# A change to a kernel

A Trainium2 kernel in raw Bass. Each change is traced through the code before it is run; then its result is given, and at the end why.

## The inputs

The reference program's inputs, by name, type and shape:

~~~text
x: float32 [8, 512, 256]
ctx_1024: float32 [8, 1024, 256]
mask_BxSxS2_bk0: bool [8, 512, 1024]
L0_xattn_w_q: float32 [256, 256]
L0_xattn_w_k: float32 [256, 256]
L0_xattn_w_v: float32 [256, 256]
L0_xattn_w_o: float32 [256, 256]
L0_ffn_w_router: float32 [256]
L0_ffn_W_qkv: float32 [768, 256]
L0_ffn_W_out: float32 [256, 256]
L0_ffn_g1: float32 [256]
L0_ffn_g2: float32 [256]
L0_ffn_W1: float32 [682, 256]
L0_ffn_W2: float32 [682, 256]
L0_ffn_W3: float32 [256, 682]
~~~

## The kernel

This version passes the check below. Parts that the changes do not touch are left out, as marked.

~~~python
from contextlib import ExitStack
import concourse.bass as bass
from concourse import mybir
P = 128
B = 8
S = 512
SK = 1024
D = 256
H = 16
HD = D // H
KC = D // P
QT = S // P
KT = SK // P
M2 = 2
H8 = H // M2
G = 4
HG = H // G
# ... lines 18 to 23 left out
ROW_MASK = NPAIR * HD
ROW_MAX = ROW_MASK + 1
ROWS = ROW_MAX + 3
CAP = 128
DFF = 682
FT = 6
# ... lines 30 to 40 left out
def take(eng, sem, n=1):
    eng.wait_ge(sem, n)
    eng.sem_inc(sem, -n)
def program(nc, io, out):
    dram = lambda name, shape, dt: nc.dram_tensor(name, shape, dt, kind="Internal").ap()
    ks_dram = dram("ks_scratch", (B, M2, ROWS, H8, SK), BF16)
    qs_dram = dram("qs_scratch", (B, M2, ROWS, H8, S), BF16)
    v_dram = dram("v_scratch", (B, SK, D), F32)
    mask_dram = dram("mask_scratch", (B, S, SK), BF16)
    with ExitStack() as top:
        sb = lambda name, shape, dt=F32: top.enter_context(nc.sbuf_tensor(name, shape, dt))
        bank = [top.enter_context(nc.psum_tensor(f"bank{i}", [P, 512], F32)) for i in range(4, 8)]
# ... lines 53 to 60 left out
def project_phase(nc, top, io, ks_dram, qs_dram, v_dram, banks, ident, flags, flags_i):
    with ExitStack() as ctx:
        sb = lambda name, shape, dt=F32: ctx.enter_context(nc.sbuf_tensor(name, shape, dt))
        sem = lambda name: top.enter_context(nc.semaphore(name))
        wq, wk, wv = (sb(n, [P, KC, D]) for n in ("wq_sb", "wk_sb", "wv_sb"))
        x_sb = [sb(f"x_in{i}", [P, QT, D]) for i in range(2)]
# ... lines 67 to 132 left out
            def load(b, i):
                take(sp, x_free)
                sp.dma_start(x_sb[i][:], io["x"][b].rearrange("(t p) d -> p t d", p=P)).then_inc(x_in[i], 16)
                take(sp, mask_free)
                sp.dma_start(mask_u8[i][:], io["mask"][b].rearrange("(t p) k -> p t k", p=P)).then_inc(mask_in[i], 16)
                take(sp, ctx_free)
                sp.dma_start(ctx_sb[i][:], io["ctxT"][b].rearrange("(c p) k -> p c k", p=P)).then_inc(ctx_in[i], 16)
            def store(b):
                for m in range(M2):
                    take(sp, parts_ready[m], 3)
                    for parts, dst, runs in ((parts_q[m], qs_dram, Q_RUNS), (parts_k[m], ks_dram, K_RUNS)):
                        blocks = dst[b, m, 0:ROW_MASK].rearrange("(r d) h k -> (d h) r k", d=HD)
                        for j, r0, n, step in runs:
                            src = parts[:, j, :].unsqueeze(1)
                            sp.dma_start(blocks[:, r0:r0 + (n - 1) * step + 1:step, :],
                                         src.broadcast_to([P, n, src.shape[2]])).then_inc(parts_stored[m], 16)
                take(sp, v_sb_ready)
                sp.dma_start(v_dram[b].rearrange("(t p) n -> p t n", p=P), v_sb[:]).then_inc(v_stored, 16)
                take(sp, rows_ready)
                for m in range(M2):
                    sp.dma_start(ks_dram[b, m, ROW_MASK], k_row[0:1, :].unsqueeze(1).broadcast_to([1, H8, SK])
                                 ).then_inc(rows_stored, 16)
                    sp.dma_start(qs_dram[b, m, ROW_MASK], nf_row[0:1, :].unsqueeze(1).broadcast_to([1, H8, S])
                                 ).then_inc(rows_stored, 16)
# ... lines 157 to 314 left out
        def _(pe):
# ... lines 316 to 320 left out
            with pe.Fori(0, B // 2) as bb:
                for i in range(2):
# ... lines 323 to 351 left out
                    for n in range(2):
                        dst = use_bank(f"c{n}")
# ... lines 354 to 367 left out
            nc.tensor.transpose(banks[7][0:1, 0:B * M2], bound[:], ident[0:B * M2, 0:B * M2]).then_inc(bound_t_ready, 1)
def maximum_phase(nc, top, io, ks_dram, qs_dram, mask_dram, pair_bank, bank, ident, flags_i):
    with ExitStack() as ctx:
        sb = lambda name, shape, dt=F32: ctx.enter_context(nc.sbuf_tensor(name, shape, dt))
        sem = lambda name: top.enter_context(nc.semaphore(name))
        ks = sb("max_ks", [P, H8, SK], BF16)
        qs = sb("max_qs", [P, H8, S], BF16)
        mask_u8 = sb("max_mask_in", [P, QT, SK], U8)
        mask_bf = sb("max_mask_bf", [P, QT, SK], BF16)
        mask_fix = sb("max_mask_fix", [P, QT, SK], BF16)
# ... lines 378 to 382 left out
        parts = sb("max_parts", [H8, 3, S], BF16)
# ... lines 384 to 392 left out
        def _(sp):
            general = sp.value_load(flags_i[0:1, 0:1], min_val=0, max_val=1)
            with sp.If(general == 1):
                with sp.Fori(0, B) as b:
                    sp.dma_start(mask_u8[:], io["mask"][b].rearrange("(t p) k -> p t k", p=P)).then_inc(mask_in, 16)
                    take(sp, mask_done)
                    sp.dma_start(mask_dram[b].rearrange("(t p) k -> p t k", p=P), mask_fix[:]).then_inc(mask_stored, 16)
                    for m in range(M2):
                        sp.dma_start(ks[0:ROW_MAX], ks_dram[b, m, 0:ROW_MAX]).then_inc(qk_in, 16)
                        sp.dma_start(qs[0:ROW_MAX], qs_dram[b, m, 0:ROW_MAX]).then_inc(qk_in, 16)
# ... lines 403 to 408 left out
        def _(dve):
            general = dve.value_load(flags_i[0:1, 0:1], min_val=0, max_val=1)
            with dve.If(general == 1):
                nc.vector.tensor_scalar(lower[:], ident[:], -BIG, None, ALU.mult).then_inc(lower_ready, 1)
                dve.sem_inc(s_read[0], 1)
                dve.sem_inc(s_read[1], 1)
                with dve.Fori(0, B) as b:
# ... lines 416 to 425 left out
                    dve.sem_inc(mask_ready, 1)
# ... lines 427 to 445 left out
        def _(pe):
            general = pe.value_load(flags_i[0:1, 0:1], min_val=0, max_val=1)
# ... lines 448 to 468 left out
def main_phase(nc, top, io, out, ks_dram, qs_dram, v_dram, mask_dram, pair_bank, bank, ident, flags_i):
    o_bank, misc = bank[0:2], bank[2:4]
    with ExitStack() as ctx:
        sb = lambda name, shape, dt=F32: ctx.enter_context(nc.sbuf_tensor(name, shape, dt))
        sem = lambda name: top.enter_context(nc.semaphore(name))
        ks = sb("ks", [P, G, HG, SK], BF16)
        qs = sb("qs", [P, G, HG, S], BF16)
        v_in_sb = [sb(f"v_in_sb{i}", [P, KT, HG * HD]) for i in range(2)]
        va = sb("va", [P, KT, G, HG, 32])
        probs = [sb(f"probs{i}", [P, HG, S]) for i in range(2)]
        mask_fix = sb("mask_fix", [P, QT, SK], BF16)
# ... lines 480 to 482 left out
        o_t = sb("o_t", [P, G, S])
        wo = sb("wo", [P, G, D])
        wqkv = sb("wqkv", [P, KC, 3 * D])
        wout = sb("wout", [P, KC, D])
        w1, w2 = (sb(n, [P, KC, FT * P]) for n in ("w1", "w2"))
        w3 = sb("w3", [P, FT, D])
        wr_b, g1_b, g2_b = (sb(n, [P, D]) for n in ("wr_b", "g1_b", "g2_b"))
        iota_r = sb("iota_r", [P, CAP])
        before = sb("before", [P, QT, S], BF16)
# ... lines 492 to 500 stand in the diff
        veps = sb("veps2", [P, QT])
# ... lines 502 to 516 stand in the diff
        k_block = sb("k_block", [P, M2, H8, CAP])
        p_t = k_block[:].rearrange("p m h k -> p (m h) k")
        sc = sb("sc", [P, H, CAP])
        s_max = sb("s_max", [P, H])
        s_den = sb("s_den", [P, H])
        o_s = sb("o_s", [P, D])
# ... lines 523 to 529 stand in the diff
        rows_set, group_in = sem("rows_set"), [sem(f"group_in{g}") for g in range(G)]
        group_free, v_in, v_in_free = sem("group_free"), [sem(f"v_in{i}") for i in range(2)], sem("v_in_free")
        va_ready, va_free = sem("va_ready"), sem("va_free")
        maskfix_in, maskfix_free = sem("maskfix_in"), sem("maskfix_free")
        s_ready, s_read = [sem(f"s_ready{i}") for i in range(2)], [sem(f"s_read{i}") for i in range(2)]
        o_ready, o_free, ot_ready, ot_free = sem("o_ready"), sem("o_free"), sem("ot_ready"), sem("ot_free")
        misc_free = [sem(f"misc_free{i}") for i in range(2)]
# ... lines 537 to 543 stand in the diff
        qv_ready, k_ready, qv_sb, kb_ready = sem("qv_ready"), sem("k_ready"), sem("qv_sb"), sem("kb_ready")
# ... lines 545 to 550 stand in the diff
        out_ready, out_stored = sem("out_ready"), sem("out_stored")
        block = ctx.enter_context(nc.Block())
        N_W = 4 + 1 + 1 + 1 + 1 + 2 + 3
        @block.sync
        def _(sp):
            general = sp.value_load(flags_i[0:1, 0:1], min_val=0, max_val=1)
            take(sp, w_zero)
            wo_rows = io["woT"].rearrange("(g j d) n -> j d g n", g=G, j=HG)
            for j in range(HG):
                sp.dma_start(wo[32 * j:32 * j + HD], wo_rows[j]).then_inc(w_in, 16)
            sp.dma_start(wqkv[:], io["wqkvT"].rearrange("(c p) n -> p c n", p=P)).then_inc(w_in, 16)
            sp.dma_start(wout[:], io["woutT"].rearrange("(c p) n -> p c n", p=P)).then_inc(w_in, 16)
            sp.dma_start(w1[:, :, 0:DFF], io["w1T"].rearrange("(c p) n -> p c n", p=P)).then_inc(w_in, 16)
            sp.dma_start(w2[:, :, 0:DFF], io["w2T"].rearrange("(c p) n -> p c n", p=P)).then_inc(w_in, 16)
            full = DFF // P
            sp.dma_start(w3[:, 0:full], io["w3T"][0:full * P].rearrange("(c p) n -> p c n", p=P)).then_inc(w_in, 16)
            sp.dma_start(w3[0:DFF - full * P, full], io["w3T"][full * P:DFF]).then_inc(w_in, 16)
# ... lines 568 to 596 stand in the diff
        @block.gpsimd
        def _(pool):
            nc.gpsimd.memset(wo[:], 0.0)
            for t in (w1, w2, w3):
                nc.gpsimd.memset(t[:], 0.0)
            pool.drain().then_inc(w_zero, 1)
            nc.gpsimd.memset(ks[ROW_MASK:ROWS], 1.0)
# ... lines 604 to 612 left out
            for t in range(QT):
                nc.gpsimd.affine_select(out=before[:, t], in_=before[:, t], compare_op=ALU.is_gt, fill=0.0,
                                        base=t * P, pattern=[[-1, S]], channel_multiplier=1)
            nc.gpsimd.affine_select(out=block_of[:], in_=block_of[:], compare_op=ALU.is_ge, fill=0.0,
                                    base=0, pattern=[[-HD, H8]], channel_multiplier=1)
            nc.gpsimd.affine_select(out=causal[:], in_=causal[:], compare_op=ALU.is_ge, fill=-1e30,
                                    base=0, pattern=[[-1, CAP]], channel_multiplier=1)
            pool.drain()
            nc.gpsimd.affine_select(out=block_of[:], in_=block_of[:], compare_op=ALU.is_gt, fill=0.0,
                                    base=HD, pattern=[[HD, H8]], channel_multiplier=-1)
            pool.drain().then_inc(consts, 1)
            def spread_v(g):
                take(pool, v_in[g % 2], 16)
                take(pool, va_free)
                nc.gpsimd.tensor_copy(va[:, :, g, :, 0:HD], v_in_sb[g % 2][:].rearrange("p t (h d) -> p t h d", h=HG)
                                      ).then_inc(va_ready, 1)
                pool.drain().then_inc(v_in_free, 1)
            def rms(col):
                take(pool, ms_ready)
                nc.gpsimd.tensor_scalar(ms[:, col + 1:col + 2], ms[:, col:col + 1], 1.0 / D, RMS_EPS, ALU.mult, ALU.add)
# ... lines 633 to 662 stand in the diff
                take(act, s_ready[pr])
                nc.scalar.activation(probs[s % 2][:, 2 * pr:2 * pr + 2, :], pair_bank[pr][:], ACT.Exp,
                                     scale=HD ** -0.5).then_inc(s_read[pr], 1)
# ... lines 666 to 673 stand in the diff
                                     ).then_inc(misc_free[1], 1)
# ... lines 675 to 682 stand in the diff
                nc.scalar.activation(sc[:], sc[:], ACT.Exp, scale=HD ** -0.5).then_inc(p_ready, 1)
                act.drain().then_inc(den_ready, 1)
            elif stage.startswith("pT"):
                n = int(stage[2])
                take(act, pT_ready)
                nc.scalar.activation(p_t[:, 4 * n:4 * n + 4, :], misc[n % 2][:].rearrange("p (h k) -> p h k", h=4), ACT.Copy
                                     ).then_inc(misc_free[n % 2], 1)
                if n == 3:
# ... lines 691 to 715 stand in the diff
            dve.sem_inc(group_free, 1)
            dve.sem_inc(va_free, 1)
            nc.vector.tensor_copy(o_sb[:], o_bank[g % 2][:]).then_inc(o_free, 1)
            dve.drain()
            nc.vector.transpose(den[:], o_sb[:])
            dve.drain()
            nc.vector.reciprocal(inv[:], den[:].rearrange("p (c r) -> p c r", r=32)[:, :, HD])
            dve.drain()
            nc.vector.tensor_copy(den[:].rearrange("p (c r) -> p c r", r=32), inv[:].unsqueeze(2).broadcast_to([P, S // 32, 32]))
            dve.drain()
            nc.vector.transpose(den2[:], den[:])
            dve.drain()
            if g == 0:
# ... lines 729 to 735 stand in the diff
            dve.drain()
            if stage == "x1":
# ... lines 738 to 748 stand in the diff
                for t in range(QT):
                    nc.vector.bn_aggr(mv[:, t], stats[:, t])
                dve.drain().then_inc(var2_ready, 1)
            elif stage == "y":
                take(dve, rstd2_ready)
                for t in range(QT):
                    nc.vector.tensor_scalar(y[:, t], x1[:, t], mv[:, t, 0:1], rstd[:, t:t + 1], ALU.subtract, ALU.mult)
                dve.drain().then_inc(y_ready, 1)
                for t in range(QT):
                    nc.vector.scalar_tensor_tensor(out=prod[:], in0=y[:, t], scalar=1.0, in1=wr_b[:], op0=ALU.mult,
                                                   op1=ALU.mult, accum_out=score[:, t:t + 1])
# ... lines 760 to 776 stand in the diff
                nc.vector.tensor_copy(x_sel[:], misc[1][:, 0:D]).then_inc(misc_free[1], 1)
                dve.drain()
                square_sum(dve, x_sel[:], 0)
                take(dve, rms_ready)
                nc.vector.scalar_tensor_tensor(out=hid[:], in0=x_sel[:], scalar=ms[:, 0:1], in1=g1_b[:],
                                               op0=ALU.mult, op1=ALU.mult).then_inc(hid_ready, 1)
# ... lines 783 to 792 stand in the diff
                    take(dve, sc_ready)
                    nc.vector.tensor_tensor(sc[:, 4 * n:4 * n + 4], misc[n % 2][:].rearrange("p (h k) -> p h k", h=4),
                                            causal[:].unsqueeze(1).broadcast_to([P, 4, CAP]), ALU.add
                                            ).then_inc(misc_free[n % 2], 1)
# ... lines 797 to 799 left out
                nc.vector.tensor_tensor(sc[:], sc[:], s_max[:].unsqueeze(2).broadcast_to([P, H, CAP]), ALU.subtract
                                        ).then_inc(scm_ready, 1)
            elif stage == "sum":
                take(dve, den_ready)
# ... lines 804 to 810 stand in the diff
                                        misc[0][:, 0:D].rearrange("p (h d) -> p h d", h=H),
                                        s_den[:].unsqueeze(2).broadcast_to([P, H, HD]), ALU.mult
                                        ).then_inc(misc_free[0], 1)
                dve.drain().then_inc(os_ready, 1)
            elif stage == "hid2":
# ... lines 816 to 859 stand in the diff
            dve.sem_inc(maskfix_free, 1)
            dve.sem_inc(group_free, G)
            dve.sem_inc(va_free, G)
            dve.sem_inc(v_in_free, 2)
            dve.sem_inc(o_free, 2)
            dve.sem_inc(ot_free, 1)
# ... lines 866 to 886 stand in the diff
                take(pe, group_in[g], 32)
            for pr in range(2):
                if s > 0:
                    take(pe, s_read[pr])
# ... lines 891 to 899 left out
                last.then_inc(s_ready[pr], 1)
        def values(pe, s):
# ... lines 902 to 905 left out
            for j in range(HG):
                last = nc.tensor.matmul(o_bank[g % 2][32 * j:32 * j + 32], va[:, t, g, j], probs[s % 2][:, j],
# ... lines 908 to 924 stand in the diff
                pe.sem_inc(maskfix_free, 1)
            values(pe, G * KT - 1)
        def transposes(dst, srcs):
            for n, src in enumerate(srcs):
                last = nc.tensor.transpose(dst[:, n * P:(n + 1) * P], src, ident[:])
            return last
        def product(dst, pairs):
            for n, (a, c) in enumerate(pairs):
# ... lines 933 to 972 stand in the diff
                m = int(stage[2])
                if m == 0:
# ... lines 975 to 980 left out
            elif stage in ("pT0", "pT1"):
                m = int(stage[2])
                if m == 0:
                    take(pe, p_ready)
                for e in range(2):
# ... lines 986 to 1052 stand in the diff
    from concourse import mybir
    from concourse.bass_utils import run_bass_kernel_spmd
    c = np.ascontiguousarray
# ... lines 1056 to 1076 left out
    io = {n: nc.dram_tensor(f"in_{n}", v.shape, mybir.dt.from_np(v.dtype), kind="ExternalInput").ap()
# ... lines 1078 to 1082 left out
~~~

## The check

Each version is built for the chip and then run in the instruction-level simulator with its race detector on. The run must end, and the outputs must be finite and agree with the reference within bounds. A version can fail by a data race, a semaphore race, a deadlock, NaN or inf, wrong values, a read of memory that it has not written, or a refusal by the build. The simulator fills memory that was never written with NaN and refuses most reads of bytes that still belong to an earlier tile.

## Change 1, to the kernel above

~~~diff
--- before.py
+++ after.py
@@ -492,9 +492,9 @@
         block_of = sb("block_of2", [P, H8])
         causal = sb("causal", [P, CAP])
         neg_half = sb("neg_half2", [P, QT])
-        x_sb = sb("x_sb", [P, QT, D])
         x1 = sb("x1", [P, QT, D])
         y = sb("y", [P, QT, D])
+        base = sb("base", [P, QT, D])
         out_sb = sb("out_sb", [P, QT, D])
         stats = sb("stats2", [P, QT, 6])
         mv = sb("mv2", [P, QT, 2])
@@ -502,15 +502,16 @@
         rstd = sb("rstd2", [P, QT])
         prod = sb("prod", [P, D])
         score = sb("score", [P, QT])
+        all_scores = sb("all_scores", [P, S])
         ties = sb("ties", [P, S])
-        ahead = sb("ahead", [P, S])
         rank = sb("rank", [P, QT])
         sel = sb("sel", [P, QT, CAP])
         sel_t = sb("sel_t", [P, S])
         x_sel = sb("x_sel", [P, D])
-        square = sb("square", [P, D])
+        x_keep = sb("x_keep", [P, D])
         ms = sb("ms", [P, 4])
         hid = sb("hid", [P, D])
+        hid2 = sb("hid2", [P, D])
         hid_t = sb("hid_t", [P, KC, CAP])
         q_t = sb("q_t", [P, KC, CAP])
         v_s = sb("v_s", [P, D])
@@ -523,7 +524,8 @@
         os_t = sb("os_t", [P, KC, CAP])
         att = sb("att", [P, D])
         r1 = sb("r1", [P, D])
-        sig = sb("sig", [P, 3 * P])
+        sig = [sb(f"sig{r}", [P, 3 * P]) for r in range(2)]
+        up = [sb(f"up{r}", [P, 3 * P]) for r in range(2)]
         gate = sb("gate", [P, FT, P])
         delta = sb("delta", [P, D])
         w_zero, w_in, consts, lower_set = sem("w_zero"), sem("w2_in"), sem("consts"), sem("lower_set")
@@ -537,7 +539,7 @@
         xres_in, xres_free = sem("xres_in"), sem("xres_free")
         wo_ready, var2_ready, rstd2_ready, y_ready = sem("wo_ready"), sem("var2_ready"), sem("rstd2_ready"), sem("y_ready")
         score_ready, spread_ready, sel_ready = sem("score_ready"), sem("spread_ready"), sem("sel_ready")
-        base_ready = sem("base_ready")
+        base_ready, base_free, all_ready = sem("base_ready"), sem("base_free"), sem("all_ready")
         gather_ready, selT_ready, selT_sb = sem("gather_ready"), sem("selT_ready"), sem("selT_sb")
         ms_ready, rms_ready, hid_ready, hidT_ready, hidT_sb = (
             sem("ms_ready"), sem("rms_ready"), sem("hid_ready"), sem("hidT_ready"), sem("hidT_sb"))
@@ -545,6 +547,7 @@
         sc_ready, scm_ready, p_ready, den_ready = sem("sc_ready"), sem("scm_ready"), sem("p_ready"), sem("p_sum")
         pT_ready, pT_sb, pv_ready, os_ready = sem("pT_ready"), sem("pT_sb"), sem("pv_ready"), sem("os_ready")
         osT_ready, osT_sb, att_ready = sem("osT_ready"), sem("osT_sb"), sem("att_ready")
+        hid2_ready, hid2T_ready, hid2T_sb = sem("hid2_ready"), sem("hid2T_ready"), sem("hid2T_sb")
         u_ready, w_ready, sig_ready, sig_used, gate_ready = (
             sem("u_ready"), sem("w_ready"), sem("sig_ready"), sem("sig_used"), sem("gate_ready"))
         ff_ready, delta_ready, scat_ready = sem("ff_ready"), sem("delta_ready"), sem("scat_ready")
@@ -568,29 +571,39 @@
             for dst, name in ((wr_b, "w_router"), (g1_b, "g1"), (g2_b, "g2")):
                 sp.dma_start(dst[:], io[name].partition_broadcast(P)).then_inc(w_in, 16)
             take(sp, rows_set)
-            def load(b):
-                for g in range(G):
-                    m, h0 = g // (G // M2), (g % (G // M2)) * HG
-                    take(sp, group_free)
-                    sp.dma_start(ks[0:ROW_MAX, g], ks_dram[b, m, 0:ROW_MAX, h0:h0 + HG, :]).then_inc(group_in[g], 16)
-                    sp.dma_start(qs[0:ROWS, g], qs_dram[b, m, :, h0:h0 + HG, :]).then_inc(group_in[g], 16)
-                    if g == G - 1:
-                        with sp.If(general == 1):
-                            take(sp, maskfix_free)
-                            sp.dma_start(mask_fix[:], mask_dram[b].rearrange("(t p) k -> p t k", p=P)).then_inc(maskfix_in, 16)
-                    take(sp, v_in_free)
-                    src = v_dram[b].rearrange("(t p) n -> p t n", p=P)[:, :, g * HG * HD:(g + 1) * HG * HD]
-                    sp.dma_start(v_in_sb[g % 2][:], src).then_inc(v_in[g % 2], 16)
+            def load_group(b, g):
+                m, h0 = g // (G // M2), (g % (G // M2)) * HG
+                take(sp, group_free)
+                sp.dma_start(ks[0:ROW_MAX, g], ks_dram[b, m, 0:ROW_MAX, h0:h0 + HG, :]).then_inc(group_in[g], 16)
+                sp.dma_start(qs[0:ROWS, g], qs_dram[b, m, :, h0:h0 + HG, :]).then_inc(group_in[g], 16)
+                if g == G - 1:
+                    with sp.If(general == 1):
+                        take(sp, maskfix_free)
+                        sp.dma_start(mask_fix[:], mask_dram[b].rearrange("(t p) k -> p t k", p=P)).then_inc(maskfix_in, 16)
+                take(sp, v_in_free)
+                src = v_dram[b].rearrange("(t p) n -> p t n", p=P)[:, :, g * HG * HD:(g + 1) * HG * HD]
+                sp.dma_start(v_in_sb[g % 2][:], src).then_inc(v_in[g % 2], 16)
+            def load_x(b):
                 take(sp, xres_free)
-                sp.dma_start(x_sb[:], io["x"][b].rearrange("(t p) d -> p t d", p=P)).then_inc(xres_in, 16)
+                sp.dma_start(x1[:], io["x"][b].rearrange("(t p) d -> p t d", p=P)).then_inc(xres_in, 16)
             def store(b):
                 take(sp, out_ready)
                 sp.dma_start(out[b].rearrange("(t p) d -> p t d", p=P), out_sb[:]).then_inc(out_stored, 16)
-            load(0)
-            load(1)
-            with sp.Fori(2, B) as b:
-                load(b)
+            for g in range(G):
+                load_group(0, g)
+            for b in range(2):
+                for g in range(G - 1):
+                    load_group(b + 1, g)
+                load_x(b)
+                load_group(b + 1, G - 1)
+            with sp.Fori(2, B - 1) as b:
+                for g in range(G - 1):
+                    load_group(b + 1, g)
                 store(b - 2)
+                load_x(b)
+                load_group(b + 1, G - 1)
+            store(B - 3)
+            load_x(B - 1)
             store(B - 2)
             store(B - 1)
             sp.wait_ge(out_stored, 16)
@@ -633,30 +646,40 @@
                 pool.drain()
                 nc.gpsimd.tensor_tensor(ms[:, col:col + 1], ms[:, col + 1:col + 2], neg_half[:, 0:1], ALU.pow
                                         ).then_inc(rms_ready, 1)
-            def norm_and_base():
+            def norm():
                 take(pool, var2_ready)
                 nc.gpsimd.tensor_scalar(veps[:], mv[:, :, 1], LN_EPS, None, ALU.add)
                 pool.drain()
                 nc.gpsimd.tensor_tensor(rstd[:], veps[:], neg_half[:], ALU.pow).then_inc(rstd2_ready, 1)
+            def make_base():
                 take(pool, y_ready)
-                nc.gpsimd.tensor_tensor(x1[:], x1[:], y[:], ALU.add).then_inc(base_ready, 1)
-            def batch(last):
-                norm_and_base()
-                spread_v(1)
+                take(pool, base_free)
+                nc.gpsimd.tensor_tensor(base[:], x1[:], y[:], ALU.add).then_inc(base_ready, 1)
+                pool.drain().then_inc(xres_free, 1)
+            def batch(first, last):
+                norm()
+                spread_v(3)
                 rms(0)
-                spread_v(2)
-                spread_v(3)
-                rms(2)
+                if not first:
+                    rms(2)
                 if not last:
                     spread_v(0)
+                    spread_v(1)
+                make_base()
+                if not last:
+                    spread_v(2)
             for g in range(G):
                 spread_v(g)
-            spread_v(0)
-            with pool.Fori(1, B - 1) as b:
-                batch(last=False)
-            batch(last=True)
-            norm_and_base()
+            for g in range(G - 1):
+                spread_v(g)
+            batch(first=True, last=False)
+            with pool.Fori(2, B - 1) as b:
+                batch(first=False, last=False)
+            batch(first=False, last=True)
+            norm()
             rms(0)
+            rms(2)
+            make_base()
             rms(2)
         def act_step(act, s):
             for pr in range(2):
@@ -666,8 +689,17 @@
         def act_ffn(act, stage):
             if stage == "selT":
                 take(act, selT_ready)
-                nc.scalar.activation(sel_t[:], misc[0][:], ACT.Copy).then_inc(misc_free[0], 1)
+                nc.scalar.activation(sel_t[:], misc[1][:], ACT.Copy).then_inc(misc_free[1], 1)
                 act.drain().then_inc(selT_sb, 1)
+            elif stage == "spread":
+                take(act, spread_ready)
+                nc.scalar.activation(all_scores[:], misc[1][:], ACT.Copy).then_inc(misc_free[1], 1)
+                act.drain().then_inc(all_ready, 1)
+            elif stage == "hid2T":
+                take(act, hid2T_ready)
+                nc.scalar.activation(hid_t[:], misc[1][:, 0:KC * CAP].rearrange("p (c k) -> p c k", c=KC), ACT.Copy
+                                     ).then_inc(misc_free[1], 1)
+                act.drain().then_inc(hid2T_sb, 1)
             elif stage == "hidT":
                 take(act, hidT_ready)
                 nc.scalar.activation(hid_t[:], misc[1][:, 0:KC * CAP].rearrange("p (c k) -> p c k", c=KC), ACT.Copy
@@ -675,8 +707,8 @@
                 act.drain().then_inc(hidT_sb, 1)
             elif stage == "qv":
                 take(act, qv_ready)
-                nc.scalar.activation(q_t[:], misc[0][:, 0:KC * CAP].rearrange("p (c k) -> p c k", c=KC), ACT.Copy)
-                nc.scalar.activation(v_s[:], misc[0][:, D:2 * D], ACT.Copy).then_inc(misc_free[0], 1)
+                nc.scalar.activation(q_t[:], misc[1][:, 0:KC * CAP].rearrange("p (c k) -> p c k", c=KC), ACT.Copy)
+                nc.scalar.activation(v_s[:], misc[1][:, D:2 * D], ACT.Copy).then_inc(misc_free[1], 1)
                 act.drain().then_inc(qv_sb, 1)
             elif stage == "exp":
                 take(act, scm_ready)
@@ -691,25 +723,38 @@
                     act.drain().then_inc(pT_sb, 1)
             elif stage == "osT":
                 take(act, osT_ready)
-                nc.scalar.activation(os_t[:], misc[1][:, 0:KC * CAP].rearrange("p (c k) -> p c k", c=KC), ACT.Copy
-                                     ).then_inc(misc_free[1], 1)
+                nc.scalar.activation(os_t[:], misc[0][:, 0:KC * CAP].rearrange("p (c k) -> p c k", c=KC), ACT.Copy
+                                     ).then_inc(misc_free[0], 1)
                 act.drain().then_inc(osT_sb, 1)
-            elif stage == "sig":
+            elif stage in ("u0", "u1"):
+                r = int(stage[1])
                 take(act, u_ready)
                 take(act, sig_used)
-                nc.scalar.activation(sig[:], misc[0][:, 0:3 * P], ACT.Exp, scale=-1.0).then_inc(sig_ready, 1)
+                nc.scalar.activation(sig[r][:], misc[0][:, 0:3 * P], ACT.Exp, scale=-1.0)
+                nc.scalar.activation(up[r][:], misc[0][:, 0:3 * P], ACT.Copy).then_inc(misc_free[0], 1)
+            elif stage in ("w0", "w1"):
+                r = int(stage[1])
+                take(act, w_ready)
+                nc.scalar.activation(gate[:, 3 * r:3 * r + 3], misc[1][:, 0:3 * P].rearrange("p (f k) -> p f k", f=3),
+                                     ACT.Copy).then_inc(misc_free[1], 1)
+                act.drain().then_inc(sig_ready, 1)
         @block.scalar
         def _(act):
-            for s in range(G * KT):
-                act_step(act, s)
-            with act.Fori(1, B) as b:
+            def batch(parts):
                 for s in range(G * KT):
                     act_step(act, s)
-                    for stage, at in ACT_SLOT:
-                        if at == s:
+                    for part, stage, at in ACT_SLOT:
+                        if at == s and part in parts:
                             act_ffn(act, stage)
-            for stage, at in ACT_SLOT:
+            batch("")
+            batch("A")
+            with act.Fori(2, B) as b:
+                batch("AB")
+            for part, stage, at in ACT_SLOT:
                 act_ffn(act, stage)
+            for part, stage, at in ACT_SLOT:
+                if part == "B":
+                    act_ffn(act, stage)
         def group_end(dve, g):
             dve.drain()
             take(dve, o_ready)
@@ -729,7 +774,7 @@
                 take(dve, ot_free)
             nc.vector.tensor_tensor(o_t[:, g], o_sb[:], den2[:], ALU.mult).then_inc(ot_ready, 1)
         def square_sum(dve, src, col):
-            nc.vector.scalar_tensor_tensor(out=square[:], in0=src, scalar=1.0, in1=src, op0=ALU.mult, op1=ALU.mult,
+            nc.vector.scalar_tensor_tensor(out=prod[:], in0=src, scalar=1.0, in1=src, op0=ALU.mult, op1=ALU.mult,
                                            accum_out=ms[:, col:col + 1])
             dve.drain().then_inc(ms_ready, 1)
         def dve_ffn(dve, stage):
@@ -738,11 +783,11 @@
                 take(dve, xres_in, 16)
                 for pr in range(2):
                     take(dve, wo_ready)
-                    nc.vector.tensor_tensor(x1[:, 2 * pr:2 * pr + 2], x_sb[:, 2 * pr:2 * pr + 2],
+                    nc.vector.tensor_tensor(x1[:, 2 * pr:2 * pr + 2], x1[:, 2 * pr:2 * pr + 2],
                                             misc[pr][:].rearrange("p (t d) -> p t d", t=2), ALU.add
                                             ).then_inc(misc_free[pr], 1)
-                dve.drain().then_inc(xres_free, 1)
                 dve.sem_inc(ot_free, 1)
+                dve.drain()
                 for t in range(QT):
                     nc.vector.bn_stats(stats[:, t], x1[:, t])
                 dve.drain()
@@ -760,17 +805,16 @@
                     dve.drain()
                 dve.drain().then_inc(score_ready, 1)
             elif stage == "rank":
-                take(dve, spread_ready)
+                take(dve, all_ready)
                 for t in range(QT):
-                    nc.vector.scalar_tensor_tensor(out=ties[:], in0=misc[0][:], scalar=score[:, t:t + 1],
+                    nc.vector.scalar_tensor_tensor(out=ties[:], in0=all_scores[:], scalar=score[:, t:t + 1],
                                                    in1=before[:, t], op0=ALU.is_equal, op1=ALU.mult)
                     dve.drain()
-                    last = nc.vector.scalar_tensor_tensor(out=ahead[:], in0=misc[0][:], scalar=score[:, t:t + 1],
+                    last = nc.vector.scalar_tensor_tensor(out=ties[:], in0=all_scores[:], scalar=score[:, t:t + 1],
                                                           in1=ties[:], op0=ALU.is_gt, op1=ALU.add,
                                                           accum_out=rank[:, t:t + 1])
                     dve.drain()
                     nc.vector.tensor_scalar(sel[:, t], iota_r[:], rank[:, t:t + 1], None, ALU.is_equal)
-                dve.drain().then_inc(misc_free[0], 1)
                 dve.drain().then_inc(sel_ready, 1)
             elif stage == "hid":
                 take(dve, gather_ready)
@@ -783,10 +827,10 @@
             elif stage == "k_block":
                 take(dve, k_ready)
                 for m in range(M2):
-                    src = misc[1][:, m * CAP:(m + 1) * CAP]
+                    src = misc[0][:, m * CAP:(m + 1) * CAP]
                     last = nc.vector.tensor_tensor(k_block[:, m], src.unsqueeze(1).broadcast_to([P, H8, CAP]),
                                                    block_of[:].unsqueeze(2).broadcast_to([P, H8, CAP]), ALU.mult)
-                last.then_inc(misc_free[1], 1)
+                last.then_inc(misc_free[0], 1)
                 dve.drain().then_inc(kb_ready, 1)
             elif stage == "softmax":
                 for n in range(4):
@@ -804,7 +848,7 @@
                 nc.vector.tensor_reduce(s_max[:], sc[:], op=ALU.add, axis=AX.X)
                 dve.drain()
                 nc.vector.reciprocal(s_den[:], s_max[:])
-                dve.drain()
+                nc.vector.tensor_copy(x_keep[:], x_sel[:])
             elif stage == "os":
                 take(dve, pv_ready)
                 nc.vector.tensor_tensor(o_s[:].rearrange("p (h d) -> p h d", h=H),
@@ -816,44 +860,39 @@
                 take(dve, att_ready)
                 nc.vector.tensor_copy(att[:], misc[0][:, 0:D]).then_inc(misc_free[0], 1)
                 dve.drain()
-                nc.vector.tensor_tensor(r1[:], x_sel[:], att[:], ALU.add)
+                nc.vector.tensor_tensor(r1[:], x_keep[:], att[:], ALU.add)
                 dve.drain()
                 square_sum(dve, r1[:], 2)
                 take(dve, rms_ready)
-                nc.vector.scalar_tensor_tensor(out=hid[:], in0=r1[:], scalar=ms[:, 2:3], in1=g2_b[:],
-                                               op0=ALU.mult, op1=ALU.mult).then_inc(hid_ready, 1)
-            elif stage == "gate":
+                nc.vector.scalar_tensor_tensor(out=hid2[:], in0=r1[:], scalar=ms[:, 2:3], in1=g2_b[:],
+                                               op0=ALU.mult, op1=ALU.mult).then_inc(hid2_ready, 1)
+            elif stage in ("gate0", "gate1"):
+                r = int(stage[4])
                 take(dve, sig_ready)
-                nc.vector.tensor_scalar(sig[:], sig[:], 1.0, None, ALU.add)
+                nc.vector.tensor_scalar(sig[r][:], sig[r][:], 1.0, None, ALU.add)
+                half = gate[:, 3 * r:3 * r + 3]
+                nc.vector.tensor_tensor(half, half, up[r][:].rearrange("p (f k) -> p f k", f=3), ALU.mult)
                 dve.drain()
-                nc.vector.reciprocal(sig[:], sig[:])
+                nc.vector.reciprocal(sig[r][:], sig[r][:])
                 dve.drain()
-                nc.vector.tensor_tensor(sig[:], sig[:], misc[0][:, 0:3 * P], ALU.mult).then_inc(misc_free[0], 1)
-                take(dve, w_ready)
-                dve.drain()
-                yield_half = gate_half[0]
-                nc.vector.tensor_tensor(gate[:, 3 * yield_half:3 * yield_half + 3],
-                                        sig[:].rearrange("p (f k) -> p f k", f=3),
-                                        misc[1][:, 0:3 * P].rearrange("p (f k) -> p f k", f=3), ALU.mult
-                                        ).then_inc(misc_free[1], 1)
+                nc.vector.tensor_tensor(half, half, sig[r][:].rearrange("p (f k) -> p f k", f=3), ALU.mult
+                                        ).then_inc(gate_ready, 1)
                 dve.drain().then_inc(sig_used, 1)
-                gate_half[0] = 1 - yield_half
-                if yield_half == 1:
-                    dve.drain().then_inc(gate_ready, 1)
             elif stage == "delta":
                 take(dve, ff_ready)
                 nc.vector.tensor_tensor(delta[:], att[:], misc[0][:, 0:D], ALU.add).then_inc(misc_free[0], 1)
                 dve.drain().then_inc(delta_ready, 1)
+            elif stage == "base":
+                take(dve, base_ready)
             elif stage == "out":
-                take(dve, base_ready)
                 take(dve, out_stored, 16)
-                for pr in range(2):
+                for pr in (1, 0):
                     take(dve, scat_ready)
-                    nc.vector.tensor_tensor(out_sb[:, 2 * pr:2 * pr + 2], x1[:, 2 * pr:2 * pr + 2],
+                    nc.vector.tensor_tensor(out_sb[:, 2 * pr:2 * pr + 2], base[:, 2 * pr:2 * pr + 2],
                                             misc[pr][:].rearrange("p (t d) -> p t d", t=2), ALU.add
                                             ).then_inc(misc_free[pr], 1)
                 dve.drain().then_inc(out_ready, 1)
-        gate_half = [0]
+                dve.sem_inc(base_free, 1)
         @block.vector
         def _(dve):
             nc.vector.tensor_scalar(lower[:], ident[:], -BIG, None, ALU.mult)
@@ -866,21 +905,24 @@
             dve.sem_inc(misc_free[0], 1)
             dve.sem_inc(misc_free[1], 1)
             dve.sem_inc(xres_free, 1)
-            dve.sem_inc(sig_used, 1)
+            dve.sem_inc(sig_used, 2)
+            dve.sem_inc(base_free, 1)
             dve.sem_inc(out_stored, 16)
             take(dve, consts)
             dve.drain().then_inc(lower_set, 1)
-            for g in range(G):
-                group_end(dve, g)
-            with dve.Fori(1, B) as b:
-                for stage in DVE_ORDER:
-                    if isinstance(stage, int):
-                        group_end(dve, stage)
-                    else:
+            def batch(parts, attention=True):
+                for part, stage in DVE_ORDER:
+                    if part == "group":
+                        if attention:
+                            group_end(dve, stage)
+                    elif part in parts:
                         dve_ffn(dve, stage)
-            for stage in DVE_ORDER:
-                if not isinstance(stage, int):
-                    dve_ffn(dve, stage)
+            batch("")
+            batch("A")
+            with dve.Fori(2, B) as b:
+                batch("AB")
+            batch("AB", attention=False)
+            batch("B", attention=False)
         def scores(pe, s, general):
             g, t = s // KT, s % KT
             if t == 0:
@@ -908,17 +950,16 @@
                                         start=(t == 0), stop=(t == KT - 1))
             if t == KT - 1:
                 last.then_inc(o_ready, 1)
-        def pe_attention(pe, with_ffn, general):
+        def pe_attention(pe, parts, general):
             if general:
                 take(pe, maskfix_in, 16)
             for s in range(G * KT):
                 scores(pe, s, general)
                 if s > 0:
                     values(pe, s - 1)
-                if with_ffn:
-                    for stage, at in PE_SLOT:
-                        if at == s:
-                            pe_ffn(pe, stage)
+                for part, stage, at in PE_SLOT:
+                    if at == s and part in parts:
+                        pe_ffn(pe, stage)
             take(pe, s_read[0])
             take(pe, s_read[1])
             if general:
@@ -933,40 +974,47 @@
                 last = nc.tensor.matmul(dst, a, c, start=(n == 0), stop=(n == len(pairs) - 1))
             return last
         def pe_ffn(pe, stage):
-            if stage == "wo":
-                take(pe, ot_ready, G)
-                for pr in range(2):
+            if stage.startswith("wo") and stage != "wout":
+                t = int(stage[2])
+                pr, e = t // 2, t % 2
+                if t == 0:
+                    take(pe, ot_ready, G)
+                if e == 0:
                     take(pe, misc_free[pr])
-                    for e in range(2):
-                        t = 2 * pr + e
-                        last = product(misc[pr][:, e * D:(e + 1) * D],
-                                       [(o_t[:, g, t * P:(t + 1) * P], wo[:, g]) for g in range(G)])
+                last = product(misc[pr][:, e * D:(e + 1) * D], [(o_t[:, g, t * P:(t + 1) * P], wo[:, g]) for g in range(G)])
+                if e == 1:
                     last.then_inc(wo_ready, 1)
             elif stage == "spread":
                 take(pe, score_ready)
-                take(pe, misc_free[0])
-                transposes(misc[0], [score[:, t:t + 1].broadcast_to([P, P]) for t in range(QT)]).then_inc(spread_ready, 1)
+                take(pe, misc_free[1])
+                transposes(misc[1], [score[:, t:t + 1].broadcast_to([P, P]) for t in range(QT)]).then_inc(spread_ready, 1)
             elif stage == "gather":
                 take(pe, sel_ready)
                 take(pe, misc_free[1])
                 product(misc[1][:, 0:D], [(sel[:, t], y[:, t]) for t in range(QT)]).then_inc(gather_ready, 1)
-                take(pe, misc_free[0])
-                transposes(misc[0], [sel[:, t] for t in range(QT)]).then_inc(selT_ready, 1)
+            elif stage == "selT":
+                take(pe, misc_free[1])
+                transposes(misc[1], [sel[:, t] for t in range(QT)]).then_inc(selT_ready, 1)
+            elif stage == "hid2T":
+                take(pe, hid2_ready)
+                take(pe, misc_free[1])
+                transposes(misc[1], [hid2[:, c * P:(c + 1) * P] for c in range(KC)]).then_inc(hid2T_ready, 1)
             elif stage == "hidT":
                 take(pe, hid_ready)
                 take(pe, misc_free[1])
                 transposes(misc[1], [hid[:, c * P:(c + 1) * P] for c in range(KC)]).then_inc(hidT_ready, 1)
-            elif stage == "qkv":
+            elif stage == "qv":
                 take(pe, hidT_sb)
+                take(pe, misc_free[1])
+                for n in range(2):
+                    product(misc[1][:, n * CAP:(n + 1) * CAP],
+                            [(wqkv[:, c, n * P:(n + 1) * P], hid_t[:, c]) for c in range(KC)])
+                product(misc[1][:, D:2 * D], [(hid_t[:, c], wqkv[:, c, 2 * D:3 * D]) for c in range(KC)]
+                        ).then_inc(qv_ready, 1)
+            elif stage == "k":
                 take(pe, misc_free[0])
                 for n in range(2):
-                    product(misc[0][:, n * CAP:(n + 1) * CAP],
-                            [(wqkv[:, c, n * P:(n + 1) * P], hid_t[:, c]) for c in range(KC)])
-                product(misc[0][:, D:2 * D], [(hid_t[:, c], wqkv[:, c, 2 * D:3 * D]) for c in range(KC)]
-                        ).then_inc(qv_ready, 1)
-                take(pe, misc_free[1])
-                for n in range(2):
-                    last = product(misc[1][:, n * CAP:(n + 1) * CAP],
+                    last = product(misc[0][:, n * CAP:(n + 1) * CAP],
                                    [(wqkv[:, c, D + n * P:D + (n + 1) * P], hid_t[:, c]) for c in range(KC)])
                 last.then_inc(k_ready, 1)
             elif stage in ("sc0", "sc1"):
@@ -986,67 +1034,84 @@
                     take(pe, misc_free[e])
                     h0 = 8 * m + 4 * e
                     transposes(misc[e], [sc[:, h] for h in range(h0, h0 + 4)]).then_inc(pT_ready, 1)
-            elif stage == "pv":
-                take(pe, pT_sb)
-                take(pe, misc_free[0])
-                for h in range(H):
+            elif stage in ("pv0", "pv1"):
+                m = int(stage[2])
+                if m == 0:
+                    take(pe, pT_sb)
+                    take(pe, misc_free[0])
+                for h in range(H8 * m, H8 * m + H8):
                     last = nc.tensor.matmul(misc[0][:, h * HD:(h + 1) * HD], p_t[:, h], v_s[:, h * HD:(h + 1) * HD],
                                             start=True, stop=True)
-                last.then_inc(pv_ready, 1)
+                if m == 1:
+                    last.then_inc(pv_ready, 1)
             elif stage == "osT":
                 take(pe, os_ready)
-                take(pe, misc_free[1])
-                transposes(misc[1], [o_s[:, c * P:(c + 1) * P] for c in range(KC)]).then_inc(osT_ready, 1)
+                take(pe, misc_free[0])
+                transposes(misc[0], [o_s[:, c * P:(c + 1) * P] for c in range(KC)]).then_inc(osT_ready, 1)
             elif stage == "wout":
                 take(pe, osT_sb)
                 take(pe, misc_free[0])
                 product(misc[0][:, 0:D], [(os_t[:, c], wout[:, c]) for c in range(KC)]).then_inc(att_ready, 1)
-            elif stage in ("up0", "up1"):
-                r = int(stage[2])
+            elif stage in ("u0", "u1", "w0", "w1"):
+                r = int(stage[1])
+                if stage == "u0":
+                    take(pe, hid2T_sb)
+                w, i, ready = (w1, 0, u_ready) if stage[0] == "u" else (w2, 1, w_ready)
+                take(pe, misc_free[i])
+                for f in range(3):
+                    last = product(misc[i][:, f * P:(f + 1) * P],
+                                   [(w[:, c, (3 * r + f) * P:(3 * r + f + 1) * P], hid_t[:, c]) for c in range(KC)])
+                last.then_inc(ready, 1)
+            elif stage in ("down0", "down1"):
+                r = int(stage[4])
+                take(pe, gate_ready)
                 if r == 0:
-                    take(pe, hidT_sb)
-                for w, dst, free, ready in ((w1, misc[0], misc_free[0], u_ready), (w2, misc[1], misc_free[1], w_ready)):
-                    take(pe, free)
-                    for f in range(3):
-                        last = product(dst[:, f * P:(f + 1) * P],
-                                       [(w[:, c, (3 * r + f) * P:(3 * r + f + 1) * P], hid_t[:, c]) for c in range(KC)])
-                    last.then_inc(ready, 1)
-            elif stage == "down":
-                take(pe, gate_ready)
-                take(pe, misc_free[0])
-                product(misc[0][:, 0:D], [(gate[:, f], w3[:, f]) for f in range(FT)]).then_inc(ff_ready, 1)
-            elif stage == "scatter":
-                take(pe, delta_ready)
-                take(pe, selT_sb)
-                for pr in range(2):
-                    take(pe, misc_free[pr])
-                    for e in range(2):
-                        t = 2 * pr + e
-                        last = nc.tensor.matmul(misc[pr][:, e * D:(e + 1) * D], sel_t[:, t * P:(t + 1) * P], delta[:],
-                                                start=True, stop=True)
-                    last.then_inc(scat_ready, 1)
+                    take(pe, misc_free[0])
+                for f in range(3 * r, 3 * r + 3):
+                    last = nc.tensor.matmul(misc[0][:, 0:D], gate[:, f], w3[:, f], start=(f == 0), stop=(f == FT - 1))
+                if r == 1:
+                    last.then_inc(ff_ready, 1)
+            elif stage in ("scat1", "scat0"):
+                pr = int(stage[4])
+                if pr == 1:
+                    take(pe, delta_ready)
+                    take(pe, selT_sb)
+                take(pe, misc_free[pr])
+                for e in range(2):
+                    t = 2 * pr + e
+                    last = nc.tensor.matmul(misc[pr][:, e * D:(e + 1) * D], sel_t[:, t * P:(t + 1) * P], delta[:],
+                                            start=True, stop=True)
+                last.then_inc(scat_ready, 1)
         @block.tensor
         def _(pe):
             in_general = pe.value_load(flags_i[0:1, 0:1], min_val=0, max_val=1)
             pe.wait_ge(w_in, 16 * N_W)
             take(pe, lower_set)
             def batches(general):
-                pe_attention(pe, False, general)
-                with pe.Fori(1, B) as b:
-                    pe_attention(pe, True, general)
+                pe_attention(pe, "", general)
+                pe_attention(pe, "A", general)
+                with pe.Fori(2, B) as b:
+                    pe_attention(pe, "AB", general)
             with pe.If(in_general == 1):
                 batches(True)
             with pe.Else():
                 batches(False)
-            for stage, at in PE_SLOT:
+            for part, stage, at in PE_SLOT:
                 pe_ffn(pe, stage)
-PE_SLOT = [("wo", 0), ("spread", 4), ("gather", 8), ("hidT", 10), ("qkv", 12), ("sc0", 14), ("sc1", 15),
-           ("pT0", 20), ("pT1", 21), ("pv", 22), ("osT", 23), ("wout", 24), ("hidT", 26), ("up0", 27), ("up1", 29),
-           ("down", 30), ("scatter", 31)]
-ACT_SLOT = [("selT", 9), ("hidT", 11), ("qv", 13), ("exp", 19), ("pT0", 20), ("pT1", 20), ("pT2", 21), ("pT3", 21),
-            ("osT", 23), ("hidT", 26), ("sig", 27), ("sig", 29)]
-DVE_ORDER = ["x1", "y", "rank", 0, "hid", "k_block", "softmax", 1, "sum", "os", "hid2", 2,
-             "gate", "gate", "delta", "out", 3]
+            for part, stage, at in PE_SLOT:
+                if part == "B":
+                    pe_ffn(pe, stage)
+PE_SLOT = [("A", "wo0", 2), ("A", "wo1", 3), ("A", "wo2", 4), ("A", "wo3", 5), ("B", "pv0", 6), ("B", "pv1", 7),
+           ("B", "selT", 8), ("A", "spread", 9), ("B", "osT", 9), ("A", "gather", 13), ("B", "wout", 14),
+           ("A", "hidT", 15), ("A", "qv", 16), ("A", "k", 17), ("B", "hid2T", 18), ("B", "u0", 19), ("B", "w0", 20),
+           ("B", "u1", 21), ("B", "w1", 22), ("A", "sc0", 23), ("A", "sc1", 24), ("B", "down0", 25), ("B", "down1", 26),
+           ("B", "scat1", 28), ("B", "scat0", 29), ("A", "pT0", 30), ("A", "pT1", 31)]
+ACT_SLOT = [("B", "selT", 8), ("A", "spread", 9), ("B", "osT", 9), ("A", "hidT", 15), ("A", "qv", 17),
+            ("B", "hid2T", 18), ("B", "u0", 19), ("B", "w0", 20), ("B", "u1", 21), ("B", "w1", 22), ("A", "exp", 27),
+            ("A", "pT0", 30), ("A", "pT1", 30), ("A", "pT2", 31), ("A", "pT3", 31)]
+DVE_ORDER = [("B", "base"), ("A", "x1"), ("A", "y"), ("B", "os"), ("A", "rank"), ("A", "hid"), ("group", 0),
+             ("B", "hid2"), ("A", "k_block"), ("group", 1), ("B", "gate0"), ("B", "gate1"), ("A", "softmax"),
+             ("B", "delta"), ("group", 2), ("B", "out"), ("A", "sum"), ("group", 3)]
 def kernel(**inputs):
     import numpy as np
     import concourse.bacc as bacc
~~~

### Trace

1. The hunks, in order.
- Tiles: `x_sb`, `ahead`, `square` go; `base`, `all_scores`, `x_keep`, `hid2`, two `sig` and two `up` come.
- Semaphores: `base_free`, `all_ready`, `hid2_ready`, `hid2T_ready`, `hid2T_sb`.
- SP: `load` splits into `load_group` and `load_x` (into `x1`), called with `store` in a new order.
- Pool: `norm`, `make_base` and `spread_v` are reordered; `make_base` writes `base` and frees `x1`.
- ACT: new `spread`, `hid2T`, `u0/u1`, `w0/w1`; several stages change bank.
- DVE: `x1` in place; `rank` reads `all_scores`; `sum` ends with a copy to `x_keep` where a `dve.drain()` stood; `hid2`, `gate0/1`, `base`, `out` are reworked.
- PE: stages split and gain part A or B; tables are rebuilt; drivers run "", "A", 6 × "AB", then a tail.

2. Trip counts. PE: "" and "A", then `Fori(2, B)` gives 6 "AB", a tail of all stages, a tail of B. A runs 1+6+1 = 8; B runs 6+1+1 = 8. DVE and ACT match. Pool: first, `Fori(2, B - 1)` = 5, last, then `norm, rms(0), rms(2), make_base, rms(2)`: norms 1+5+1+1 = 8, `rms(2)` 0+5+1+2 = 8. Counts agree.

3. SP loads against consumers. Groups 0..3 of batch 0, then for b=0: groups 0..2 of batch 1, `load_x(0)`, group 3. Does x(0) arrive before DVE's first "A"? Groups 0..2 of batch 1 need only group ends 0..2 of batch 0, which lie in DVE `batch("")`. Yes. Middle, b=2: groups 0..2 of batch 3, `store(0)` fed by `out` after group 2 of that trip, `load_x(2)` needing `make_base` of x(1), itself after `base_free` from that `out`; then group 3. Last: `store(5)`, `load_x(7)`, `store(6)`, `store(7)`. No cycle.

4. Pool V spreads. `va_free` starts at 4: batch 0 takes 4; spreads 0..2 of batch 1 follow group ends 0..2. `batch(first)` has `norm`, then `spread_v(3)`, needed by PE from about step 25, while `norm` needs only `x1` stats from steps 2 to 5. `make_base` waits for `out`, which follows group 2; `spread_v(2)` after it serves the next batch. It closes.

5. PE bank walk in one "AB": wo0/wo2 take banks 0/1, freed by `x1`. pv0 takes 0, freed by `os`; selT takes 1, freed by ACT at 8; spread takes 1, freed by ACT at 9; osT takes 0, freed by ACT at 9. gather takes 1, freed by `hid`; wout 0, freed by `hid2`; hidT and qv take 1, freed by ACT at 15 and 17; k takes 0, freed by `k_block`. hid2T takes 1; u0/u1 take 0, w0/w1 take 1, freed by ACT. Scores are freed by `softmax`, down0 by `delta`, scat1 and scat0 by `out` in order 1, 0, then pT. DVE's order `hid`, group 0, `hid2`, `k_block`, group 1, gates, `softmax`, `delta`, group 2, `out`, `sum`, group 3 never waits for a later PE stage. No deadlock appears in the printed lines.

6. Shared tiles between parts. Does ACT `hid2T` overwrite `hid_t` while `k` reads it? It waits on `hid2T_ready`, whose transposes follow `k` on PE, and the Trainium skill's tensor page says matmuls complete in program order. Closed. `sel`: `rank` waits `all_ready`, behind PE spread, behind selT. Closed. `p_t` aliases `k_block`: `k_ready` comes after pv on PE. `v_s`: qv at 16 follows pv at 6 and 7. `gate`: `w_ready` follows the earlier down1.

7. `x1`, `y`, `base`. `y` is rewritten after DVE `base` took `base_ready`, so the Pool read is complete. `x1` is reloaded after `pool.drain().then_inc(xres_free, 1)`. `base` is rewritten after `base_free`, placed after a drain. Initial 1 serves the first trip. Closed.

8. `sig` and `up`. `sig_used` starts at 2; u0 and u1 take one each, gates return one each. `act.drain().then_inc(sig_ready, 1)` covers sig, up and gate. Inside the gate, `half` and the reciprocal are separated by drains from their readers. Closed.

9. Space. The printed tiles sum to about 205184 bytes; net growth is 5632 bytes. The tiles at lines 480 to 482 and 53 to 60 are left out, so the total cannot be formed. Reuse of `ties` and `prod` holds growth down; nothing here decides a refusal.

10. Reused discards: `ties` is now input and output of the second rank instruction, elementwise in place, with `dve.drain()` before and after. `prod` in `square_sum` follows drains. Closed.

11. The removed drain. `sum` now ends: `nc.vector.reciprocal(s_den[:], s_max[:])`, `nc.vector.tensor_copy(x_keep[:], x_sel[:])`, with no drain and no increment. `s_den` is next read by `os`: `s_den[:].unsqueeze(2).broadcast_to(...)`. In the attention trips, is something between? `("A", "sum")` is followed by `("group", 3)`, and `group_end` opens with `dve.drain()`. Closed there. `x_keep` is likewise drained before `hid2`.

12. The tail: `batch("AB", attention=False)` skips group 3, so `sum` is its last work. Then `batch("B", attention=False)` begins with `base`, with its `take(dve, base_ready)`; `x1` and `y` are not in B; then `os`: `take(dve, pv_ready)` and the `tensor_tensor` reading `s_den`.

13. Could a semaphore order the read of `s_den` after its write? Nothing after the reciprocal increments a semaphore before `os`. `base_ready` comes from Pool after `y_ready` and `base_free`, both raised before `sum`. `pv_ready` comes from PE after `pT_sb`, which follows ACT `exp` and pT; none waits for `sum`. So neither wait implies that the reciprocal has written.

14. Does in-order DVE issue suffice? The vector page of the Trainium skill says the pipeline flush does not make a same-engine read-after-write safe without a semaphore. It measures that one intervening DVE op removes staleness, and the `x_keep` copy is one; so values may survive. The race check asks for ordering, though. The old gate had `take(dve, w_ready)` followed by `dve.drain()` before reading `sig`, and the old `sum` drained before `os`.

15. Other tail adjacencies: `hid` to `hid2` has drains before `r1` and `square_sum`; `gate1` drains; `delta` drains; `out` drains before `sum`. `x_keep` in the last B is read after the drain in `os`.

16. Weighing: the pipeline's waits, banks and counts close. The write of `s_den` by the last `sum` and its read by the following `os` have no semaphore between them that orders them on any schedule. The forecast is a reported data race on `s_den` in SBUF; the chief doubt is whether the intervening copy satisfies the detector.

Verdict before the run: it fails with a data race (chance of passing: 25 in 100).

### Result

The version passed the check.

## Why change 1 passed

A near version deadlocked:

~~~text
DeadlockException: Deadlock detected!
simulate(): machine quiescent with 5 timeline(s) still parked — deadlock:
  Core 0: PL waits for SP, SP waits for PL.
  The program has branches, so an instruction said to be still to come may never run.
  Core 0: PL is stuck at I-2196 (EventSemaphore, just before kernel.py:638): v_in0 (Sem175) is 0 and must be >= 16. SP I-1956 (DMACopy, kernel.py:585) would add 16, but comes 6 instructions after I-1948, where SP is stuck; 3 more instructions would add to it.
[cut]
~~~

From that version to this one:

~~~diff
--- before.py
+++ after.py
@@ -593,16 +593,18 @@
                 load_group(0, g)
             for b in range(2):
+                for g in range(G - 1):
+                    load_group(b + 1, g)
                 load_x(b)
-                for g in range(G):
-                    load_group(b + 1, g)
+                load_group(b + 1, G - 1)
             with sp.Fori(2, B - 1) as b:
-                load_x(b)
                 for g in range(G - 1):
                     load_group(b + 1, g)
                 store(b - 2)
+                load_x(b)
                 load_group(b + 1, G - 1)
+            store(B - 3)
             load_x(B - 1)
-            for b in range(B - 3, B):
-                store(b)
+            store(B - 2)
+            store(B - 1)
             sp.wait_ge(out_stored, 16)
         @block.gpsimd
~~~

The pass hung most on SP's place for `load_x` relative to Pool's spreads. `load_x(1)` takes `xres_free`, which only `pool.drain().then_inc(xres_free, 1)` in `make_base` returns. In `batch(first=True, last=False)` Pool runs `spread_v(0)` and `spread_v(1)` of batch 2 before `make_base()`, so it first needs the V loads of groups 0 and 1 of batch 2.

This version issues groups 0 to 2 with `for g in range(G - 1): load_group(b + 1, g)` and only then `load_x(b)`. Group 3 comes after; its spread follows in Pool's next batch. In the loop, `load_x(b)` again follows the groups, and `store(b - 2)` comes before it; the `out_stored` it adds lets the next `out` run and return the `base_free` on which `load_x(b + 1)` depends.

The near version ran `load_x(b)` before those groups. Its message has Pool at `v_in0` = 0 and SP stuck ahead of the `DMACopy` that would add 16, each waiting for the other. SP's semaphore is not named, and Pool also returns `v_in_free` to SP, but the message's counts fit `xres_free` at `load_x(1)`. With each `take` counted as one instruction, the V load of group 0 of batch 2 is the sixth instruction after that wait. Three more printed loads then add to `v_in[0]`: group 2 of batch 2, and groups 0 and 2 in the loop. The diff's other move, of `store(B - 3)`, lies after that wait. The deciding rule comes from the code: each in-order stream's wait must be fed by something earlier than the wait that depends on it.

The trace in hindsight. The forecast failed at step 12 and its weighing in step 16: both leave out the `dve.drain()` with which `dve_ffn` opens. Step 14 noted that one intervening DVE operation removes the measured staleness, and noted that `nc.vector.tensor_copy(x_keep[:], x_sel[:])` is one. The passing version does contain `nc.vector.reciprocal(s_den[:], s_max[:])`, the copy, then the `s_den` read in the tail, but with the drains that open `dve_ffn` for `base` and `os` between, and the detector did not report it. That pass does not settle the pair without those drains.

Step 3 wrote "No cycle" after checking `base_free` and `out`, and step 4 checked `va_free`, but neither set `spread_v(0)` and `spread_v(1)` before `make_base()` against SP's `load_group` order. The printed `batch` in Pool and SP's loops show that order.

Step 4's "`make_base` waits for `out`" is not true of its first call, which the initial `base_free` serves, as step 7 says. Step 3's "need only group ends 0..2" leaves out `take(sp, v_in_free)` in `load_group`, which Pool's spreads return, so those loads wait for Pool as well. Step 9's growth of 5632 bytes recounts correctly.

To carry over. When a load is moved in one engine's stream, list for its free-semaphore every wait the freeing engine meets before the increment, and check that the loads feeding those waits are issued earlier. Before a same-engine read after its write is called a race, look for a drain at the opening of each stage between them, as in `dve_ffn`.
